# Order of the TensorE work on the last chunk's FFN tiles, with filler transposes ahead of the final tile

A Trainium2 kernel in raw Bass, reviewed for correctness before it was run.

## The reference

~~~python
import numpy as np
import jax
import jax.numpy as jnp
def _softmax(x, axis=-1):
    return jax.nn.softmax(x, axis=axis)
def _gelu(x):
    return jax.nn.gelu(x, approximate=True)
def _silu(x):
    return jax.nn.silu(x)
def _sigmoid(x):
    return jax.nn.sigmoid(x)
def _layernorm(x, axis=-1, eps=1e-05):
    m = jnp.mean(x, axis=axis, keepdims=True)
    v = jnp.var(x, axis=axis, keepdims=True)
    return (x - m) / jnp.sqrt(v + eps)
def _scatter_add(tgt, idx, src, axis=0):
    return tgt.at[idx].add(src)
def _segment_sum(src, seg, n):
    return jax.ops.segment_sum(src, seg, n)
kernel_name = 'mk_seq_preln_d1_jaxref_r4_6cd3c4'
def setup_inputs(seed: int=0):
    np.random.seed(seed)
    _w = jnp.asarray
    def _L0_attn_setup():
        import jax, jax.numpy as jnp
        import numpy as np
        D_MODEL = 512
        N_QUERY = 4
        N_HEAD = 8
        D_HEAD = D_MODEL // (N_QUERY * N_HEAD)
        D_KV = D_HEAD * N_HEAD
        BATCH, SEQ = (2, 512)
        key = jax.random.key(seed)
        ks = jax.random.split(key, 5)
        w_scale = 1.0 / np.sqrt(D_MODEL).astype(np.float32)
        x = jax.random.normal(ks[0], (BATCH, SEQ, D_MODEL), jnp.float32)
        Wq = jax.random.normal(ks[1], (D_MODEL, D_MODEL), jnp.float32) * w_scale
        Wk = jax.random.normal(ks[2], (D_KV, D_MODEL), jnp.float32) * w_scale
        Wv = jax.random.normal(ks[3], (D_KV, D_MODEL), jnp.float32) * w_scale
        memory = jax.random.normal(ks[4], (D_KV, D_KV), jnp.float32) * 0.02
        memory_norm = jnp.ones((D_KV, 1), jnp.float32)
        memory_weight = jnp.ones((1,), jnp.float32)
        return dict(x=x, Wq=Wq, Wk=Wk, Wv=Wv, memory=memory, memory_norm=memory_norm, memory_weight=memory_weight)
    _L0_attn_in = _L0_attn_setup()
    def _L0_ffn_setup():
        import jax, jax.numpy as jnp
        import numpy as np
        _FP8_DTYPE = jnp.float8_e4m3fn
        _FP8_MAX = 448.0
        key = jax.random.key(seed)
        k_x, k_w = jax.random.split(key)
        B, S, IN, OUT = (2, 2048, 512, 512)
        x = jax.random.normal(k_x, (B, S, IN), dtype=jnp.float32)
        w_f32 = jax.random.normal(k_w, (OUT, IN), dtype=jnp.float32) * 0.02
        weight = w_f32.astype(_FP8_DTYPE)
        weight_scale = jnp.asarray(1.5, dtype=jnp.float32)
        input_scale = jnp.asarray(0.75, dtype=jnp.bfloat16)
        return {'x': x, 'weight': weight, 'weight_scale': weight_scale, 'input_scale': input_scale}
    _L0_ffn_in = _L0_ffn_setup()
    _d = {'L0_attn_x': _L0_attn_in['x'], 'L0_attn_Wq': _L0_attn_in['Wq'], 'L0_attn_Wk': _L0_attn_in['Wk'], 'L0_attn_Wv': _L0_attn_in['Wv'], 'L0_attn_memory': _L0_attn_in['memory'], 'L0_attn_memory_norm': _L0_attn_in['memory_norm'], 'L0_attn_memory_weight': _L0_attn_in['memory_weight'], 'L0_ffn_weight': _L0_ffn_in['weight'], 'L0_ffn_weight_scale': _L0_ffn_in['weight_scale'], 'L0_ffn_input_scale': _L0_ffn_in['input_scale']}
    _x0 = _d['L0_attn_x']
    _d['L0_attn_x'] = jax.random.normal(jax.random.fold_in(jax.random.key(seed), 1), (2, 2048, 512), dtype=_x0.dtype)
    del _x0
    return _d
def reference(L0_attn_x, L0_attn_Wq, L0_attn_Wk, L0_attn_Wv, L0_attn_memory, L0_attn_memory_norm, L0_attn_memory_weight, L0_ffn_weight, L0_ffn_weight_scale, L0_ffn_input_scale):
    def _L0_attn_ref(x, Wq, Wk, Wv, memory, memory_norm, memory_weight):
        import jax, jax.numpy as jnp
        import numpy as np
        D_MODEL = 512
        N_QUERY = 4
        N_HEAD = 8
        D_HEAD = D_MODEL // (N_QUERY * N_HEAD)
        D_KV = D_HEAD * N_HEAD
        BATCH, SEQ = (2, 512)
        b, s, d = x.shape
        q = x @ Wq.T
        k = x @ Wk.T
        v = x @ Wv.T
        qh = q.reshape(b, s, N_QUERY, N_HEAD, D_HEAD)
        kh = k.reshape(b, s, N_HEAD, D_HEAD)
        vh = v.reshape(b, s, N_HEAD, D_HEAD)
        scale = np.float32(1.0 / np.sqrt(np.float32(D_HEAD)))
        scores = jnp.einsum('bsqhd,bthd->bqhst', qh, kh) * scale
        probs = jax.nn.softmax(scores, axis=-1)
        a_dot = jnp.einsum('bqhst,bthd->bsqhd', probs, vh)
        a_dot = a_dot.reshape(b, s, N_QUERY * N_HEAD, D_HEAD)
        sigma_q = jax.nn.elu(q.reshape(b, s, N_QUERY, D_KV))
        a_mem = sigma_q @ memory / (sigma_q @ memory_norm)
        a_mem = a_mem.reshape(b, s, N_QUERY * N_HEAD, D_HEAD)
        w = jax.nn.sigmoid(memory_weight)
        out = a_dot * (1.0 - w) + a_mem * w
        return out.reshape(b, s, D_MODEL)
    def _L0_ffn_ref(x, weight, weight_scale, input_scale):
        import jax, jax.numpy as jnp
        import numpy as np
        _FP8_DTYPE = jnp.float8_e4m3fn
        _FP8_MAX = 448.0
        orig_dtype = x.dtype
        w = weight.astype(orig_dtype) * weight_scale.astype(orig_dtype)
        s_f32 = input_scale.astype(jnp.float32)
        x_scaled = x.astype(jnp.float32) / s_f32
        x_fp8 = jnp.clip(x_scaled, -_FP8_MAX, _FP8_MAX).astype(_FP8_DTYPE)
        x_qdq = x_fp8.astype(orig_dtype) * s_f32.astype(orig_dtype)
        return jnp.einsum('bsi,oi->bso', x_qdq, w)
    x = L0_attn_x
    x = x + _L0_attn_ref(_layernorm(x, axis=-1), L0_attn_Wq, L0_attn_Wk, L0_attn_Wv, L0_attn_memory, L0_attn_memory_norm, L0_attn_memory_weight)
    x = x + _L0_ffn_ref(_layernorm(x, axis=-1), L0_ffn_weight, L0_ffn_weight_scale, L0_ffn_input_scale)
    return x
_drawn_inputs = setup_inputs
def setup_inputs(seed=0):
    import zlib
    import numpy as np
    out = dict(_drawn_inputs(seed))
    spreads = {'L0_attn_memory_norm': (1.0, 0.2)}
    factors = {'L0_attn_Wk': 2.805, 'L0_attn_Wv': 2.705}
    for name, (base, spread) in spreads.items():
        noise = np.random.default_rng([zlib.crc32(name.encode()), seed]).standard_normal(out[name].shape)
        drawn = base * np.exp(spread * noise) if base else spread * noise
        out[name] = jnp.asarray(drawn.astype(out[name].dtype))
    for name, factor in factors.items():
        out[name] = (out[name] * factor).astype(out[name].dtype)
    return out
~~~

## The kernel before

This version passed the check below.

Parts that the change does not touch are left out, as marked.

~~~python
import math
from contextlib import ExitStack
import concourse.bass as bass
import numpy as np
from concourse import mybir
from concourse.alu_op_type import AluOpType as ALU
F32 = mybir.dt.float32
BF16 = mybir.dt.bfloat16
F32R = mybir.dt.float32r
I32 = mybir.dt.int32
U8 = mybir.dt.uint8
ACT = mybir.ActivationFunctionType
AX = mybir.AxisListType
P = 128
BATCH, SEQ, DM = 2, 2048, 512
HEADS, QG, DH = 8, 4, 16
KV = HEADS * DH
CH = 512
CPB = SEQ // CH
NG = BATCH * CPB
TPC = CH // P
KT = DM // P
NT = NG * TPC
ST = SEQ // P
VW = 32
SPLIT = 3
NORM_COPIES = VW // HEADS
Q_PART = (0, 0, 0, 1, 1, 2)
K_PART = (0, 1, 2, 0, 1, 0)
TERMS = len(Q_PART)
ROWS = TERMS * DH
QK_LOADS = TERMS + SPLIT
HEAD_LOADS = QK_LOADS + 2
AUG = ROWS + SPLIT
SCALE = DH ** -0.5
LN_EPS = 1e-5
FP8_MAX = 448.0
ONE_FREE, TWO_FREE, THREE_FREE = 1, 2, 3
EARLY_UNITS = 2
SIXTEEN_FREE = 16
WARM_UP_TURNS = 20
LATE = 2
SLOTS = 3
LATE_TILE = ST - 1
RING = 3
LATE_AT = (5, 7)
UNIT_TILE = [0, 0, LATE_TILE] + [j for j in range(1, LATE_TILE) for _ in range(2)]
UNIT_HALF = [0, 1, 0] + [h for j in range(1, LATE_TILE) for h in range(2)]
UNITS = len(UNIT_TILE)
LAST_UNIT = {j: u for u, j in enumerate(UNIT_TILE)}
WEIGH_AT = {LAST_UNIT[j] + SLOTS: j for j in range(LATE_TILE)}
WEIGH_LATE_AT = (6, 24)
assert LATE_TILE % RING == 0
LAST_HEAD = NG * HEADS - 1
TILE_UNITS = ST // 2
LAST_UNITS = TPC * TILE_UNITS
LAST_RING = 2 * RING
LAST_PRODUCT_AT = (5, 6, 7, 8)
PREFETCH_FROM = CPB + 1
EXP_UNIT = 4 * math.log(2)
LOWEST = -126 / 4
ROUND = 1.5 * 2.0 ** 21 + 127 / 4
LATE_STEPS = 7
LEADING = 1.35546875
LEADING_BITS = -2 ** 31 + int((LEADING - 1) * 2 ** 23)
POWER = (-0.7377522587776184, 2.045482635498047, -2.835566759109497, 2.6208724975585938, -1.8281514644622803)
GUARD_MARGIN = 1.02
GUARD_LIMIT = 130.0 / (EXP_UNIT * GUARD_MARGIN)
GUARD_OFFSET = 3.0 / EXP_UNIT
GUARD_STEPS = 10
DECODE_STEPS = 8
FLOAT8_STEPS = 6
FFN_PRODUCT_AT = (10, 14, 18, 22)
MEMORY_AT = (12, 26)
WEIGHT_PAIR = KT - 1
WEIGHT_TURN_AT = (22, 24, 26, 28)
def attention_ffn(nc, x, Wq, Wk, Wv, memory, memory_norm, memory_weight, weight, weight_scale, input_scale, out,
# ... lines 78 to 80 left out
    sigma_kept = nc.dram_tensor("sigma_kept", (NG * QG, P, CH), F32, kind="Internal").ap()
    with ExitStack() as ctx:
        def sb(name, shape, dt):
            return ctx.enter_context(nc.sbuf_tensor(name, shape, dt))
        def sem(name):
            return ctx.enter_context(nc.semaphore(name))
        ps = ctx.enter_context(nc.psum_tensor("ps", [P, 8, 512], F32))
        resid = sb("resid", [P, NT, DM], F32)
        ident = sb("ident", [P, P], F32)
        ident_bf = sb("ident_bf", [P, P], BF16)
        head_ones = sb("head_ones", [P, P], BF16)
# ... lines 92 to 170 left out
        last_ffn_tp = [ps[:, i, 0:CH // 2].bitcast(BF16) for i in range(2)]
        last_ffn = [ps[:, 2 + t, :] for t in range(TPC)]
        x_loaded = [sem(f"x_loaded{i}") for i in range(2)]
        x_tile_loaded = [sem(f"x_tile_loaded{t}") for t in range(TPC)]
# ... lines 175 to 435 left out
        def _(pool_e):
            pool_e.memset(ident[:, :], 0.0).then_inc(zeros_set, 1)
            pool_e.memset(ident_bf[:, :], 0.0).then_inc(zeros_set, 1)
            pool_e.memset(head_ones[:, :], 1.0).then_inc(zeros_set, 1)
            pool_e.wait_ge(zeros_set, 3)
            for m in (ident, ident_bf):
                pool_e.affine_select(out=m[:, :], in_=m[:, :], compare_op=ALU.not_equal, fill=1.0, base=0,
                                     pattern=[[-1, P]], channel_multiplier=1).then_inc(consts_set, 1)
# ... lines 444 to 609 left out
        def _(pe):
            pe.sem_inc(v_proj_ready, ONE_FREE)
            pe.wait_ge(consts_set, 6)
            for i in range(WARM_UP_TURNS):
                pe.transpose(n2[:, 0:P], ident[:, :], ident[:, :])
            def turn_weight(j):
                pe.wait_ge(wq_loaded[j] if j < KT else wkv_loaded, 16 if j < KT else 32)
                for k in range(KT):
                    src = wq_raw[:, j, k * P:k * P + P] if j < KT else wkv_raw[:, j - KT, k * P:k * P + P]
                    last = pe.transpose(ps[:, j, k * P:k * P + P], src, ident[:, :])
                last.then_inc(w_turned, 1)
            for j in range(KT):
                turn_weight(j)
            def turn_xn(c, ks):
                pe.wait_ge(xn_ready, c + 1)
                for k in ks:
                    pe.wait_ge(xnT_ready, c * KT + k + 1)
                    for t in range(TPC):
                        last = pe.transpose(tp[k % 2][:, t * P:t * P + P], xn[:, t, k * P:k * P + P], ident[:, :])
                    last.then_inc(tp_ready, 1)
            def query_norms(c):
# ... lines 631 to 682 left out
            def last_chunk(c, par):
# ... lines 684 to 701 left out
                for b in range(BATCH):
                    last = pe.transpose(ranges_turned[:, b, :], bound[:, 6, b:b + 1], ident[:, :])
                last.then_inc(ranges_ready, 1)
                for t in range(1, TPC):
                    project_v(c, par, t)
            pe.wait_ge(w_copied, 2)
            turn_xn(0, range(KT // 2))
            pe.wait_ge(w_copied, KT)
            for k in range(KT // 2):
                project(0, 0, 0, range(k, k + 1))
                turn_xn(0, range(KT // 2 + k, KT // 2 + k + 1))
            project(0, 0, 0, range(KT // 2, KT))
            for j in (KT, KT + 1):
                turn_weight(j)
            for c in range(NG - 1):
                chunk(c, c % 2, first_guard=c == CPB)
            last_chunk(NG - 1, (NG - 1) % 2)
            def strip(dst, par, j, q):
                for c in range(P // VW):
                    keys = j * P + c * VW
                    last = pe.matmul(dst[VW * c:VW * c + VW, :], k_st[0:AUG, par, keys:keys + VW],
                                     q_st[0:AUG, par, q * CH:q * CH + CH], start=True, stop=True)
                return last
            def unit_scores(unit, par, j, half_u):
                for x in range(2):
                    last = strip(sc[unit % SLOTS][:, x, :], par, j, 2 * half_u + x)
                return last
            def score_early_units():
                for u in range(EARLY_UNITS):
                    unit_scores(u, 0, UNIT_TILE[u], UNIT_HALF[u]).then_inc(early_scores, 1)
            pe.wait_ge(key_ones_loaded, 16)
            pe.wait_ge(operands_loaded[0], 16 * HEAD_LOADS)
            pe.wait_ge(v_tile_ready, NG)
            pe.wait_ge(part3_ready, NG * (QG + 1) - 2)
            score_early_units()
            pe.wait_ge(wide_ready, 1)
            bound_too_wide = pe.value_load(wide[0:1, 0:1], min_val=0, max_val=1)
            with pe.If(bound_too_wide):
                pe.wait_ge(v_tile_ready, NG + ONE_FREE)
                pe.wait_ge(part3_ready, NG * (QG + 1))
                with pe.Fori(0, NG * HEADS) as n:
                    pe.wait_ge(gm_loaded, n * (16 * QK_LOADS) + 16 * QK_LOADS)
                    for u in range(QG * TPC):
                        pe.wait_ge(gm_scores_used, n * (QG * TPC) + u + ONE_FREE)
                        for c4 in range(CPB):
                            last = pe.matmul(ps[:, c4, :], q_st[0:ROWS, 0, u * P:u * P + P],
                                             k_st[0:ROWS, 0, c4 * CH:c4 * CH + CH], start=True, stop=True)
                        last.then_inc(gm_scores, 1)
                    pe.wait_ge(gm_scores_used, n * (QG * TPC) + QG * TPC + ONE_FREE)
                    pe.transpose(ps[0:QG * TPC, 6, 0:P], row_max[:, :], ident[:, :]).then_inc(gm_turned, 1)
                pe.wait_ge(gm_loaded, 16 * QK_LOADS * (NG * HEADS + 1) + 32)
                score_early_units()
                pe.wait_ge(early_scores, 2 * EARLY_UNITS)
            for u in range(EARLY_UNITS):
                pe.wait_ge(early_scores, u + 1)
                pe.sem_inc(scores_ready, 1)
            pe.wait_ge(v_tile_ready, NG + ONE_FREE)
            pe.wait_ge(part3_ready, NG * (QG + 1))
            def scores(n, par, u):
                unit = n * UNITS + u
                if unit < EARLY_UNITS:
                    return
                pe.wait_ge(probs_ready, unit - SLOTS + 1 + THREE_FREE)
                unit_scores(unit, par, UNIT_TILE[u], UNIT_HALF[u]).then_inc(scores_ready, 1)
            def late_strip(n, par, d):
                if d == 0:
                    pe.wait_ge(acc_read, n + TWO_FREE)
                else:
                    pe.wait_ge(late_taken, n * LATE + 1)
                strip(acc[1 - par], par, LATE_TILE, 2 + d).then_inc(late_scores, 1)
            def weigh(n, par, j, held, places, first, last_tile):
                by_place = held.rearrange("p (i c s) -> p c i s", c=P // VW, s=VW)
                for c in range(P // VW):
                    last = pe.matmul(acc[par][VW * c:VW * c + VW, :].rearrange("v (i s) -> v i s", s=VW)[:, places, :],
                                     v_st[:, par, j, :], by_place[:, c, places, :], start=first, stop=last_tile)
                return last
            def weigh_v(n, par, j):
                weigh(n, par, j, probs[:, j % RING, :], slice(0, QG * TPC), j == 0, j == LATE_TILE - 1).then_inc(pv_done, 1)
            def weigh_late(n, par, half_t):
                middle = QG * TPC // 2
                if half_t == 0:
                    weigh(n, par, LATE_TILE, late_probs, slice(0, middle), False, False)
                else:
                    pe.wait_ge(late_ready, n + 1)
                    weigh(n, par, LATE_TILE, late_probs, slice(middle, 2 * middle), False, False).then_inc(pv_done, 1)
            def ffn_product(tile, n, k):
                if k == 0:
                    if n < LAST_HEAD:
                        pe.wait_ge(late_taken, n * LATE + LATE)
                    else:
                        pe.wait_ge(acc_read, n + TWO_FREE)
                    pe.wait_ge(xqT_loaded, (tile + 1) * 16 * KT + SIXTEEN_FREE)
                for c in range(P // VW):
                    last = pe.matmul(ffn_ps[VW * c:VW * c + VW, :], xqT[:, k, VW * c:VW * c + VW], wT_ffn[:, k, :],
                                     start=(k == 0), stop=(k == KT - 1))
                if k == KT - 1:
                    last.then_inc(ffn_ready, 1)
            def memory_products(i, half_q):
                if half_q == 0:
                    if i == 0:
                        pe.wait_ge(scal, 4)
                    pe.wait_ge(sigma_loaded, i * 16 + 16)
                    pe.wait_ge(late_taken, 2 * i * LATE + LATE)
                else:
                    pe.wait_ge(am_used, i * 2 + 1 + ONE_FREE)
                for t in range(2):
                    for c in range(P // VW):
                        tokens = (2 * half_q + t) * P + c * VW
                        last = pe.matmul(am[VW * c:VW * c + VW, t, :], sigma_st[:, tokens:tokens + VW], mem_aug[:, :],
                                         start=True, stop=True)
                last.then_inc(am_ready, 1)
            def turn_ffn_weight(k, n):
                if k == 0:
                    pe.wait_ge(late_taken, n * LATE + LATE)
                    pe.wait_ge(dec, KT * DECODE_STEPS)
                else:
                    pe.wait_ge(wf_copied, k)
                for a in range(KT):
                    last = pe.transpose(weight_tp[:, a * P:a * P + P], w_val[:, a, k * P:k * P + P], ident_bf[:, :])
                last.then_inc(wf_turned, 1)
            def head(n):
                par, trip = n % 2, n // 2
                ffn = trip - HEADS // 2
                pe.wait_ge(operands_loaded[par], (trip + 1) * 16 * HEAD_LOADS)
                for u in range(UNITS):
                    scores(n, par, u)
                    if u == SLOTS:
                        pe.wait_ge(acc_read, n + 1)
                        if par == 1:
                            pe.wait_ge(am_used, trip * 2 + 2 + ONE_FREE)
                        elif trip == WEIGHT_PAIR + 1:
                            pe.wait_ge(wf_copied, KT)
                        elif ffn > 0:
                            pe.wait_ge(y_ready, ffn + ONE_FREE)
                    if u in WEIGH_AT:
                        weigh_v(n, par, WEIGH_AT[u])
                    elif u + UNITS in WEIGH_AT and n > 0:
                        weigh_v(n - 1, 1 - par, WEIGH_AT[u + UNITS])
                    if u in LATE_AT:
                        late_strip(n, par, LATE_AT.index(u))
                    if u in WEIGH_LATE_AT:
                        weigh_late(n, par, WEIGH_LATE_AT.index(u))
                    if par == 0:
                        if u in MEMORY_AT:
                            memory_products(trip, MEMORY_AT.index(u))
                    elif ffn >= 0:
                        if u in FFN_PRODUCT_AT:
                            ffn_product(ffn, n, FFN_PRODUCT_AT.index(u))
                    elif trip == WEIGHT_PAIR and u in WEIGHT_TURN_AT:
                        turn_ffn_weight(WEIGHT_TURN_AT.index(u), n)
            def last_scores(v):
                unit = LAST_HEAD * UNITS + v
                t, pair = divmod(v, TILE_UNITS)
                by_tile = q_st[0:AUG, 1, :].rearrange("r (q t s) -> r t q s", q=QG, t=TPC)[:, t, :, :]
                pe.wait_ge(probs_ready, unit - SLOTS + 1 + THREE_FREE)
                for x in range(2):
                    for c in range(P // VW):
                        keys = (2 * pair + x) * P + c * VW
                        last = pe.matmul(sc[unit % SLOTS][VW * c:VW * c + VW, x, :], k_st[0:AUG, 1, keys:keys + VW], by_tile,
                                         start=True, stop=True)
                last.then_inc(scores_ready, 1)
            def last_weigh(v):
                t, pair = divmod(v, TILE_UNITS)
                by_place = last_probs[:, v % LAST_RING, :, :, :].rearrange("p x q (c s) -> p x c q s", c=P // VW)
                if pair == 0:
                    if t == 0:
                        pe.wait_ge(acc_read, LAST_HEAD + 1)
                        pe.wait_ge(am_used, LAST_HEAD // 2 * 2 + 2 + ONE_FREE)
                    elif t == 1:
                        pe.wait_ge(y_ready, (NG - 1) * TPC + ONE_FREE)
                    else:
                        pe.wait_ge(acc_read, LAST_HEAD + t - 1 + TWO_FREE)
                for x in range(2):
                    for c in range(P // VW):
                        last = pe.matmul(acc[1 - t % 2][VW * c:VW * c + VW, 0:QG * VW].rearrange("v (q s) -> v q s", q=QG),
                                         v_st[:, 1, 2 * pair + x, :], by_place[:, x, c, :, :],
                                         start=(pair == 0 and x == 0), stop=(pair == TILE_UNITS - 1 and x == 1))
                last.then_inc(pv_done, 1)
            for n in range(LAST_HEAD):
                head(n)
            pe.wait_ge(operands_loaded[1], (LAST_HEAD // 2 + 1) * 16 * HEAD_LOADS)
            for v in range(LAST_UNITS):
                last_scores(v)
                if v + UNITS in WEIGH_AT:
                    weigh_v(LAST_HEAD - 1, 0, WEIGH_AT[v + UNITS])
                if v >= SLOTS:
                    last_weigh(v - SLOTS)
                if v in LAST_PRODUCT_AT:
                    ffn_product((NG - 1) * TPC - 1, LAST_HEAD, LAST_PRODUCT_AT.index(v))
            for v in range(LAST_UNITS - SLOTS, LAST_UNITS):
                pe.wait_ge(probs_ready, LAST_HEAD * UNITS + v + 1 + THREE_FREE)
                last_weigh(v)
            def last_ffn_turn(t):
                pe.wait_ge(xq_ready, (NG - 1) * TPC + t + 1)
                if t >= 2:
                    pe.wait_ge(xqT_ready, t - 1)
                for k in range(KT):
                    last = pe.transpose(last_ffn_tp[t % 2][:, k * P:k * P + P], xq[:, t, k * P:k * P + P], ident_bf[:, :])
                last.then_inc(xq_turned, 1)
            def last_ffn_product(t):
                pe.wait_ge(xqT_ready, t + 1)
                for k in range(KT):
                    last = pe.matmul(last_ffn[t], last_xqT[:, t, k, :], wT_ffn[:, k, :], start=(k == 0), stop=(k == KT - 1))
                last.then_inc(ffn_ready, 1)
            last_ffn_turn(0)
            for t in range(1, TPC):
                last_ffn_turn(t)
                last_ffn_product(t - 1)
            last_ffn_product(TPC - 1)
        @block.vector
        def _(dve):
            dve.sem_inc(am_used, ONE_FREE)
            dve.sem_inc(acc_read, TWO_FREE)
            dve.sem_inc(n2_used, ONE_FREE)
            dve.sem_inc(gm_scores_used, ONE_FREE)
            dve.sem_inc(y_ready, ONE_FREE)
            def statistics(c):
                for t in range(TPC):
                    if c == 0:
                        dve.wait_ge(x_tile_loaded[t], 16)
                    last = dve.bn_stats(stats[:, t, :], resid[:, bass.ds(c * TPC + t, 1), :].rearrange("p a d -> p (a d)"))
                last.then_inc(stats_ready, 1)
            def mean_and_variance(par):
                for t in range(TPC):
                    last = dve.bn_aggr(moments[:, par, t, :], stats[:, t, :])
                last.then_inc(moments_ready, 1)
            def normalise(c, par):
                dve.wait_ge(rstd_ready, c + 1)
                dve.wait_ge(tp_ready, c * KT)
                for t in range(TPC):
                    last = dve.tensor_scalar(xn[:, t, :], resid[:, bass.ds(c * TPC + t, 1), :].rearrange("p a d -> p (a d)"),
                                             moments[:, par, t, 0:1], rstd[:, par, t:t + 1], ALU.subtract, ALU.mult)
                last.then_inc(xn_ready, 1)
            statistics(0)
            dve.wait_ge(stats_ready, 1)
            mean_and_variance(0)
            normalise(0, 0)
            dve.wait_ge(e_neg_ready, 1)
            dve.tensor_scalar(one_plus, e_neg, 1.0, None, ALU.add).then_inc(scal, 1)
            dve.wait_ge(scal, 1)
            dve.reciprocal(w_mem, one_plus).then_inc(scal, 1)
            dve.wait_ge(scal, 2)
            dve.tensor_scalar(w_dot, w_mem, -1.0, 1.0, ALU.mult, ALU.add).then_inc(scal, 1)
            dve.tensor_scalar(mem_aug[:, 0:KV], mem_aug[:, 0:KV], w_mem, None, ALU.mult).then_inc(scal, 1)
            dve.tensor_copy(s_col, s_raw[:, :]).then_inc(scal, 1)
            dve.wait_ge(scal, 5)
            dve.reciprocal(inv_s, s_col).then_inc(scal, 1)
            dve.tensor_tensor(sw, s_col, ws_col, ALU.mult).then_inc(scal, 1)
            def last_part(c, o):
                i = c * (QG + 1) + o
                dve.wait_ge(part2_ready, i + 1)
                dve.tensor_tensor(parts[:, o, 2, :], pj[i % len(pj)], parts[:, o, 1, :], ALU.subtract).then_inc(part3_ready, 1)
            def largest_norm(c, of_keys):
                dve.wait_ge(n2_ready, 2 * c + of_keys + 1)
                dve.tensor_reduce(norm2[:, c:c + 1, of_keys], n2, AX.X, ALU.max).then_inc(n2_used, 1)
            def decode_weight(a):
                first = a * DECODE_STEPS
                mag, sign, twice = tile_work
                if a == 0:
                    dve.wait_ge(w8_loaded, 16)
                    for o in range(QG + 1):
                        dve.wait_ge(parts_stored[o], 16 * SPLIT * (NG + 1))
                dve.tensor_copy(mag, w8[:, a, :].bitcast(U8)).then_inc(dec, 1)
                dve.wait_ge(dec, first + 1)
                dve.tensor_scalar(sign, mag, 128.0, 128.0, ALU.is_ge, ALU.mult).then_inc(dec, 1)
                dve.wait_ge(dec, first + 2)
                dve.tensor_tensor(mag, mag, sign, ALU.subtract).then_inc(dec, 1)
                dve.wait_ge(dec, first + 3)
                dve.tensor_scalar(mag.bitcast(I32), mag, 960.0, 2.0 ** 20, ALU.add, ALU.mult).then_inc(dec, 1)
                dve.wait_ge(dec, first + 4)
                dve.tensor_scalar(twice, mag, 2.0, -2.0 ** -6, ALU.mult, ALU.add).then_inc(dec, 1)
                dve.wait_ge(dec, first + 5)
                dve.tensor_tensor(mag, mag, twice, ALU.min).then_inc(dec, 1)
                dve.tensor_scalar(sign, sign, -2.0 / 128.0, 1.0, ALU.mult, ALU.add).then_inc(dec, 1)
                dve.wait_ge(dec, first + 7)
                dve.tensor_tensor(w_val[:, a, :], mag, sign, ALU.mult).then_inc(dec, 1)
            def guard_sums(b):
                dve.wait_ge(n2_used, (b + 1) * CPB * 2 + ONE_FREE)
                dve.wait_ge(keys_summed, (b + 1) * CPB)
                chunks, step = slice(b * CPB, (b + 1) * CPB), b * GUARD_STEPS
                dve.tensor_reduce(k_total[:, b:b + 1], k_sum[:, chunks], AX.X, ALU.add).then_inc(gd, 1)
                dve.tensor_reduce(bound[:, 0, b:b + 1], norm2[:, chunks, 0], AX.X, ALU.max).then_inc(gd, 1)
                dve.tensor_reduce(bound[:, 1, b:b + 1], norm2[:, chunks, 1], AX.X, ALU.max).then_inc(gd, 1)
                dve.wait_ge(gd, step + 1)
                dve.scalar_tensor_tensor(k_mean_sq[:, b:b + 1], k_total[:, b:b + 1], 1.0 / SEQ ** 2, k_total[:, b:b + 1],
                                         ALU.mult, ALU.mult).then_inc(k_mean_ready, 1)
                dve.wait_ge(gd, step + 3)
                dve.tensor_tensor(bound[:, 2, b:b + 1], bound[:, 0, b:b + 1], bound[:, 1, b:b + 1], ALU.mult).then_inc(bound_in, 1)
            def guard_products(b):
                dve.wait_ge(k_mean_norm, b + 1)
                dve.tensor_tensor(bound[:, 3, b:b + 1], bound[:, 0, b:b + 1], k_norm[b], ALU.mult).then_inc(bound_in, 1)
            def guard_range(b):
                dve.wait_ge(bound_root, b + 1)
                dve.tensor_tensor(bound[:, 6, b:b + 1], bound[:, 4, b:b + 1], bound[:, 5, b:b + 1], ALU.add).then_inc(range_ready, 1)
            def guard_value(b):
                step = b * GUARD_STEPS + 3
                dve.tensor_tensor(bound[:, 7, b:b + 1], bound[:, 4, b:b + 1], bound[:, 5, b:b + 1], ALU.subtract).then_inc(gd, 1)
                dve.wait_ge(gd, step + 1)
                dve.tensor_scalar(bound[:, 8, b:b + 1], bound[:, 7, b:b + 1], -GUARD_MARGIN / 2, GUARD_OFFSET, ALU.mult, ALU.add)\
                    .then_inc(gd, 1)
                dve.wait_ge(gd, step + 2)
                dve.tensor_copy(guard_bf[:, b, 0:1], bound[:, 8, b:b + 1]).then_inc(gd, 1)
                dve.wait_ge(gd, step + 3)
                dve.tensor_tensor(guard_rest[:, b:b + 1], bound[:, 8, b:b + 1], guard_bf[:, b, 0:1], ALU.subtract).then_inc(gd, 1)
                dve.wait_ge(gd, step + 4)
                dve.tensor_copy(guard_bf[:, b, 1:2], guard_rest[:, b:b + 1]).then_inc(gd, 1)
                dve.wait_ge(gd, step + 5)
                dve.tensor_tensor(guard_bf[:, b, 2:3], guard_rest[:, b:b + 1], guard_bf[:, b, 1:2], ALU.subtract).then_inc(gd, 1)
                dve.wait_ge(gd, step + 6)
                dve.tensor_copy(guard_parts[:, b, :], guard_bf[:, b, :]).then_inc(gd, 1)
            def fill_guard_rows(b):
                dve.wait_ge(gd, (b + 1) * GUARD_STEPS)
                if b == 0:
                    dve.wait_ge(ones_set, 2)
                else:
                    dve.wait_ge(guard_stored, 16 * CPB * SPLIT)
                for i in range(SPLIT):
                    dve.tensor_scalar(guard_rows[:, i, :], ones_row[:, :], guard_parts[:, b, i:i + 1], None, ALU.mult)\
                        .then_inc(guard_rows_ready, 1)
            def add_sigma(c, o):
                dve.wait_ge(epos_ready, c * QG + o + 1)
                dve.wait_ge(sigma_stored[o], 16 * (c + 1))
                dve.scalar_tensor_tensor(sigma[:, o, :], epos[:, o % 2, :], -1.0, pj[(c * (QG + 1) + o) % len(pj)],
                                         ALU.add, ALU.max).then_inc(sigma_ready, 1)
            def sum_keys(c):
                i = c * (QG + 1) + QG
                dve.wait_ge(part1_ready, i + 1)
                dve.tensor_reduce(k_sum[:, c:c + 1], pj[i % len(pj)], AX.X, ALU.add).then_inc(keys_summed, 1)
            def rest(c, o):
                i = c * (QG + 1) + o
                here = pj[i % len(pj)]
                dve.wait_ge(part1_ready, i + 1)
                dve.tensor_tensor(here, here, parts[:, o, 0, :], ALU.subtract).then_inc(rest_ready, 1)
            def chunk(c, par, first_guard=False):
                for o in range(QG + 1):
                    if o < QG:
                        add_sigma(c, o)
                    else:
                        sum_keys(c)
                    rest(c, o)
                    if o >= 1:
                        last_part(c, o - 1)
                    elif c > 0:
                        largest_norm(c - 1, 1)
                    if o == 1:
                        dve.wait_ge(stats_ready, c + 2)
                        mean_and_variance(1 - par)
                    if first_guard:
                        if o == 0:
                            guard_sums(0)
                        elif o == 1:
                            guard_products(0)
                        elif o == 3:
                            guard_range(0)
                            guard_value(0)
                            fill_guard_rows(0)
                    if o == 2:
                        normalise(c + 1, 1 - par)
                last_part(c, QG)
                largest_norm(c, 0)
                if c + 2 < NG:
                    dve.wait_ge(x_loaded[par], (c - par) * 8 + 32)
                    statistics(c + 2)
            def last_chunk(c):
                for o in range(QG):
                    add_sigma(c, o)
                    rest(c, o)
                    if o >= 1:
                        last_part(c, o - 1)
                    else:
                        largest_norm(c - 1, 1)
                largest_norm(c, 0)
                largest_norm(c, 1)
                sum_keys(c)
                guard_sums(1)
                guard_products(1)
                rest(c, QG)
                guard_range(1)
            dve.wait_ge(x_loaded[1], 16)
            statistics(1)
            for c in range(NG - 1):
                chunk(c, c % 2, first_guard=c == CPB)
            last_chunk(NG - 1)
            dve.wait_ge(ranges_ready, 1)
            dve.tensor_reduce(widest[0:1, :], ranges_turned, AX.XY, ALU.max).then_inc(widest_ready, 1)
            dve.wait_ge(widest_ready, 1)
            dve.tensor_scalar(wide[0:1, :], widest[0:1, :], GUARD_LIMIT, None, ALU.is_gt).then_inc(wide_ready, 1)
            guard_value(1)
            last_part(NG - 1, QG - 1)
            last_part(NG - 1, QG)
            fill_guard_rows(1)
            dve.wait_ge(wide_ready, 1)
            bound_too_wide = dve.value_load(wide[0:1, 0:1], min_val=0, max_val=1)
            with dve.If(bound_too_wide):
                with dve.Fori(0, NG * HEADS) as n:
                    for u in range(QG * TPC):
                        dve.wait_ge(gm_scores, n * (QG * TPC) + u + 1)
                        dve.tensor_reduce(row_max[:, u:u + 1], ps[:, 0:CPB, :], AX.XY, ALU.max).then_inc(gm_scores_used, 1)
                    dve.wait_ge(gm_turned, n + 1)
                    turned = ps[0:QG * TPC, 6, 0:P]
                    dve.tensor_scalar(gm_parts[:, 0, :], turned, -1.0, None, ALU.mult).then_inc(gm_step, 1)
                    dve.wait_ge(gm_step, n * 3 + 1)
                    dve.scalar_tensor_tensor(gm_rest[:, :], turned, -1.0, gm_parts[:, 0, :], ALU.mult, ALU.subtract)\
                        .then_inc(gm_step, 1)
                    dve.wait_ge(gm_step, n * 3 + 2)
                    dve.tensor_copy(gm_parts[:, 1, :], gm_rest[:, :]).then_inc(gm_step, 1)
                    dve.wait_ge(gm_step, n * 3 + 3)
                    dve.tensor_tensor(gm_parts[:, 2, :], gm_rest[:, :], gm_parts[:, 1, :], ALU.subtract).then_inc(gm_split, 1)
                dve.wait_ge(gm_stored, 16 * (NG * HEADS + 1))
# ... lines 1111 to 1228 left out
            def last_out(t):
                dve.wait_ge(ffn_ready, (NG - 1) * TPC + t + 1)
                if t == 0:
                    dve.wait_ge(y_stored, 16 * NG)
                dve.scalar_tensor_tensor(y_out[:, t, :], last_ffn[t], sw, resid[:, NT - TPC + t, :], ALU.mult, ALU.add)\
                    .then_inc(y_ready, 1)
            for t in range(TPC):
# ... lines 1236 to 1242 left out
def kernel(L0_attn_x, L0_attn_Wq, L0_attn_Wk, L0_attn_Wv, L0_attn_memory, L0_attn_memory_norm, L0_attn_memory_weight,
# ... lines 1244 to 1259 left out
    aps = [nc.dram_tensor(f"in_{name}", a.shape, mybir.dt.from_np(a.dtype), kind="ExternalInput").ap()
           for name, a in inputs.items()]
    out = nc.dram_tensor("out", (BATCH * SEQ, DM), F32, kind="ExternalOutput").ap()
    q_aug = nc.dram_tensor("q_aug", (NG * HEADS, ROWS, QG * CH), BF16, kind="Internal").ap()
    k_aug = nc.dram_tensor("k_aug", (NG * HEADS, ROWS, CH), BF16, kind="Internal").ap()
    v_aug = nc.dram_tensor("v_aug", (NG, HEADS, P, TPC * VW), F32, kind="Internal").ap()
    guard = nc.dram_tensor("guard", (NG * HEADS, SPLIT, QG * CH), BF16, kind="Internal").ap()
# ... lines 1267 to 1270 left out
~~~

## The change

In the kernel's tail, the product of the third FFN tile no longer queues behind the turn of the fourth, which has to wait for the last quantised tile. `last_ffn_product(TPC - 2)` is issued as soon as its own operand is copied. Twenty identity transposes then fill TensorE's wait, so that its clock is still up when the final turn and product arrive. The filler goes into the PSUM bank that the final product overwrites, so it needs no extra space.

~~~diff
--- before.py
+++ after.py
@@ -903,11 +903,15 @@
                 for k in range(KT):
                     last = pe.matmul(last_ffn[t], last_xqT[:, t, k, :], wT_ffn[:, k, :], start=(k == 0), stop=(k == KT - 1))
                 last.then_inc(ffn_ready, 1)
             last_ffn_turn(0)
-            for t in range(1, TPC):
+            for t in range(1, TPC - 1):
                 last_ffn_turn(t)
                 last_ffn_product(t - 1)
+            last_ffn_product(TPC - 2)
+            for i in range(WARM_UP_TURNS):
+                pe.transpose(last_ffn[TPC - 1][:, 0:P], ident[:, :], ident[:, :])
+            last_ffn_turn(TPC - 1)
             last_ffn_product(TPC - 1)
         @block.vector
         def _(dve):
             dve.sem_inc(am_used, ONE_FREE)
~~~

## The check

The check is the build for the chip, then a run in the instruction-level simulator with its race detector on. The run must end, and the outputs must be finite and agree with the reference within bounds. The ways it can end:

A. it passes
B. a data race: two accesses to the same memory (SBUF, PSUM or DRAM) that nothing orders, a PSUM bank conflict among them
C. a semaphore race: a wait that different increments can meet, or an increment or clear that is not ordered with a wait and can change what the wait sees
D. deadlock or hang: instructions wait on each other for ever, whether the build finds the cycle, the simulator stops, or the run times out
E. NaN or inf turns up in an output or on the way
F. wrong values: finite, but they differ from the reference by more than the check allows
G. a read of memory that was never written or still holds another tile's data, or an access out of bounds
H. the build refuses the kernel: no space, an operand or instruction that the hardware rules do not allow, or a check of the builder such as low-precision accumulation
I. the chip stops the program with an error

## The review, before the run

**New order on TensorE.** Before: turn 0, turn 1, product 0, turn 2, product 1, turn 3, product 2, product 3. After: turn 0, turn 1, product 0, turn 2, product 1, product 2, twenty transposes, turn 3, product 3. Each turn and each product still runs exactly once.

**Deadlock (largest structural risk).**
- Product 2 now waits `xqT_ready >= 3` before turn 3 is issued. That count needs the copy of tile 2, which needs `xq_turned >= 3`. Turn 2 has already given that.
- A cycle would need the copy of tile 2 to sit behind something that only turn 3 or a later product provides. The copies are counted in tile order on `xqT_ready`, so copy 3 cannot precede copy 2.
- `xq_ready` for tile 3 depends on attention results. All `last_weigh` calls precede the tail on TensorE.
- `last_out(t)` waits `ffn_ready` at `(NG - 1) * TPC + t + 1`. Product 2 now comes earlier relative to turn 3, so this wait is only met sooner.
- The copying code is not shown. A copier that works on tile 3's statistics first would still not depend on turn 3.

**Semaphore counts.** `xq_turned` and `ffn_ready` each still get four tail increments, in tile order and from the same engine. The fillers increment nothing. Turn 3's `xqT_ready >= 2` is already implied by product 2's wait for 3. No wait gains a second way to be met.

**Filler destination.**
- `last_ffn[TPC - 1]` is `ps[:, 5, :]`, so the fillers write bank 5, columns 0 to 127.
- `last_ffn_tp` is in banks 0 and 1, and products 0 to 2 use banks 2 to 4. Copies of turned tiles and `last_out(0..2)` therefore read other banks while the fillers run.
- Bank 5's earlier use appears to be the score slots, three slots of two banks. `LAST_HEAD * UNITS` is 63 * 31 = 1953, divisible by 3, so slot 2 last serves v = 29.
- TensorE waits `probs_ready` for v = 29, 30 and 31 in the loop over `range(LAST_UNITS - SLOTS, LAST_UNITS)`. That loop runs before the tail, so the bank's last score reader is ordered ahead of the fillers.
- The fillers no longer have turn 3's `xq_ready` wait in front of them. This would matter only if hidden code used bank 5 as scratch for tile 3.

**Filler against product 3.** Both are TensorE instructions in program order. Product 3 opens with `start=(k == 0)` over all 512 columns, so identity data cannot accumulate into the result. The Trainium skill's PSUM page says that a first matmul clears the written bits of its whole bank and overwrites. The only reader, `last_out(3)`, waits for the increment on product 3's final matmul.

**Turn 3 into bank 1.** Its previous content, tile 1, was copied before `xqT_ready` reached 2. `last_xqT[:, t, k, :]` has a separate place for each tile, so nothing is reused in flight.

**Filler operands.** `ident` is F32 [128, 128], set by GpSimd, and TensorE waited `consts_set >= 6` at its start. It is still an operand in the last chunk, in the `ranges_turned` transposes. No shown line writes it later.

**Legality.** The call has the form of the existing start-up loop `pe.transpose(n2[:, 0:P], ident[:, :], ident[:, :])`: F32 in, F32 PSUM out, 128 columns inside one bank. Repeated same-engine writes to one region already passed there. The mixed bf16 turns are unchanged.

**Numerics.** No operand or accumulation order of any product changes. The fillers affect only time and the clock gate.

**Least trusted place.** The fillers write bank 5 before `xq_ready` for tile 3, and the other engines' tail code is partly left out. The visible layout gives no other user of that bank in the tail.

A 93%, B 3%, C 0.5%, D 2%, E 0.3%, F 0.5%, G 0.3%, H 0.3%, I 0.1%.

Forecast: A

## The result

The version passed the check. It also gave the right result on a Trainium2 chip.

## An earlier try

An earlier version of this change failed with a data race:

~~~text
PsumBankConflict: PSUM bank conflict (core 0): PE WRITE(ps) and the earlier DVE READ(ps) both use PSUM bank 6, partitions 0-31, and nothing orders them: the earlier instruction is DVE instruction #1705 and engine PE is only synchronized with DVE instructions through #1704. Two engines may not access one 2048-byte PSUM bank within the same 32-partition quadrant at the same time, reads included and whether or not their bytes overlap (here partitions 0-127 on DVE and 0-127 on PE): the bank is one single-ported RAM per partition and the hardware does not arbitrate. On trn2 the NEFF runs to completion and NRT reports TRAINIUM_NC_ERROR_TYPE_PSUM_COLLISION (NRT_EXEC_COMPLETED_WITH_ERR, code 1004), a colliding read can return corrupted data and a colliding Activation or DVE write is mostly dropped; measured for every pairing of a PE write, an Activation read or write and a DVE read or write in one block, clean across quadrants and across banks. Order the two with a semaphore wait, or put them on different banks. (neuron-cc's scheduler fences such pairs, in a pass concourse does not run; Tile serializes the accesses to each PSUM bank.)
[cut]
~~~

From that version to this one:

~~~diff
--- before.py
+++ after.py
@@ -903,19 +903,19 @@
                 for k in range(KT):
                     last = pe.matmul(last_ffn[t], last_xqT[:, t, k, :], wT_ffn[:, k, :], start=(k == 0), stop=(k == KT - 1))
                 last.then_inc(ffn_ready, 1)
             last_ffn_turn(0)
             for t in range(1, TPC - 1):
                 last_ffn_turn(t)
                 last_ffn_product(t - 1)
             last_ffn_product(TPC - 2)
             for i in range(WARM_UP_TURNS):
-                pe.transpose(ps[:, 6, 0:P], ident[:, :], ident[:, :])
+                pe.transpose(last_ffn[TPC - 1][:, 0:P], ident[:, :], ident[:, :])
             last_ffn_turn(TPC - 1)
             last_ffn_product(TPC - 1)
         @block.vector
         def _(dve):
             dve.sem_inc(am_used, ONE_FREE)
             dve.sem_inc(acc_read, TWO_FREE)
             dve.sem_inc(n2_used, ONE_FREE)
             dve.sem_inc(gm_scores_used, ONE_FREE)
             dve.sem_inc(y_ready, ONE_FREE)
~~~

## Why

**The destination bank decides it.** The earlier try and this version differ in one line. `pe.transpose(ps[:, 6, 0:P], ident[:, :], ident[:, :])` failed with a PSUM bank conflict. `pe.transpose(last_ffn[TPC - 1][:, 0:P], ident[:, :], ident[:, :])` passed. The new order of turns and products is the same in both, so the failed try's conflict came from the bank chosen for the fillers.

**Why bank 6 was open.** The tool reports a DVE read of bank 6, instruction #1705, while PE was synchronized with DVE only through #1704. The fillers stand before `last_ffn_turn(TPC - 1)`, whose first line is `pe.wait_ge(xq_ready, (NG - 1) * TPC + t + 1)`. So TensorE has not yet waited for tile 3 to be quantised.

The likely reader is DVE's read of tile 3's accumulator. `last_weigh` writes `acc[1 - t % 2]`, which for t = 3 is `acc[0]`. The last acc_read waits there, `pe.wait_ge(acc_read, LAST_HEAD + t - 1 + TWO_FREE)` for t = 2 and 3, cover the readings of earlier tiles. That `acc[0]` is bank 6 is inferred: its definition is left out. The message names the tensor `ps`, the bank and the engine, not the view that was read.

**Why bank 5 is closed.** `last_ffn` is `ps[:, 2 + t, :]`, so t = 3 is bank 5. If the three score slots occupy banks 0 to 5, bank 5 belongs to slot 2. UNITS is 31, so `LAST_HEAD * UNITS` is 63 * 31 = 1953, a multiple of 3. LAST_UNITS is 32, so slot 2 is last filled at v = 29.

The loop `for v in range(LAST_UNITS - SLOTS, LAST_UNITS):` waits `probs_ready` for v = 29, 30 and 31. It comes before the whole tail on TensorE, so the last score reader is done before any filler. Product 3 is the only later writer shown, and `last_out(3)` the only visible later reader. That reader waits for `ffn_ready` from product 3's final matmul.

**Values.** Product 3 follows the fillers on the same engine, and its first matmul has `start=(k == 0)`. By the Trainium skill's PSUM page such a matmul clears the bank's written bits and overwrites, so the identity left in columns 0 to 127 does not add in. Both the simulator and the chip gave the right result.

**No hang.** Product 2 waits `pe.wait_ge(xqT_ready, t + 1)`, a count of 3. Turn 2, which feeds the third copy, stands earlier in TensorE's code.

**Small slips.**
- Fillers in bank 6: shown above to fail.
- Product 2 placed ahead of turn 2 (not run): the waiter, product 2, would stand before the holder, turn 2, in the same instruction stream, and TensorE would wait for ever.
- Fillers in banks 2 to 4 after those products (not run): results could be overwritten while `last_out` still has to read them, since TensorE's tail has no wait on `y_ready`.
- Fillers in bank 5 after product 3 has begun (not run): they would destroy the partial sum.

**Not settled.** The evidence does not show the identity of #1705, the allocation of `acc` and `sc`, or whether the fillers save any time.

## On a chip

The chip run settles the values, but neither run shown says whether the fillers keep the clock up, which is their purpose. The Trainium skill's TensorE page says that transpose mode does not count as PE-busy the same way for the clock gate, so the gain has to be measured.

## The review in hindsight

The review was right. The deciding step was the one on the filler destination: it resolved `last_ffn[TPC - 1]` to bank 5, found v = 29 as the slot's last use by 1953 being a multiple of 3, and closed it with the `probs_ready` wait for v = 29.

It also named the order that the change gave up: "The fillers no longer have turn 3's `xq_ready` wait in front of them." The earlier try, which failed on bank 6 at that same place in the code, fits this being the weak point. Calling it the least trusted place was well aimed.

One link stayed an inference, and the review said so with "appears to be": that bank 5 is score slot 2. The slot definitions are left out.

## What to carry to other kernels

When filler work is put into a wait, the filler runs before that wait, so its destination must be free under the waits already passed and not under the one it fills. Check the earlier reads and writes of the chosen PSUM bank on every other engine, by whole bank and not by columns. A bank that the same engine is about to overwrite with a starting matmul is a candidate, but each earlier access to it by another engine must still be shown to be awaited before the filler.
